# A change to a kernel

A Trainium2 kernel in Tile. Each change is traced through the code before it is run; then its result is given, and at the end why.

## The inputs

From the reference program:

~~~python
kernel_name = 'mk_prb_d2_jaxref_r4_6b225a'
~~~

The reference program's inputs, by name, type and shape:

~~~text
L0_attn_x: float32 [2, 2048, 256]
L0_attn_c_attn_w: float32 [256, 768]
L0_attn_c_attn_b: float32 [768]
L0_attn_c_proj_w: float32 [256, 256]
L0_attn_c_proj_b: float32 [256]
L0_ffn_ln_g: float32 [256]
L0_ffn_ln_b: float32 [256]
L0_ffn_abel_w: float32 [256, 256]
L0_ffn_abel_b: float32 [256]
L0_ffn_gate_w_moe: float32 [256, 8]
L0_ffn_gate_b_moe: float32 [8]
L0_ffn_w1: float32 [8, 256, 1024]
L0_ffn_b1: float32 [8, 1024]
L0_ffn_w2: float32 [8, 1024, 256]
L0_ffn_b2: float32 [8, 256]
L0_ffn_gens: float32 [3, 256, 256]
L0_ffn_mix_w: float32 [512, 1]
L0_ffn_mix_b: float32 [1]
L1_attn_in_proj_w: float32 [1024, 256]
L1_attn_conv_w: float32 [512, 1, 4]
L1_attn_conv_b: float32 [512]
L1_attn_x_proj_w: float32 [48, 512]
L1_attn_dt_proj_w: float32 [512, 16]
L1_attn_dt_proj_b: float32 [512]
L1_attn_A_log: float32 [512, 16]
L1_attn_D: float32 [512]
L1_attn_out_proj_w: float32 [256, 512]
L1_ffn_weight: float32 [256, 256]
L1_ffn_alpha: float32 [1]
L1_ffn_bias: float32 [256]
~~~

## The kernel

This version passes the check below. Parts that the changes do not touch are left out, as marked.

~~~python
from contextlib import ExitStack
import numpy as np
import concourse.bass as bass
import concourse.tile as tile
from concourse import mybir
from concourse.masks import make_identity
from concourse._compat import with_exitstack
F32 = mybir.dt.float32
AF = mybir.ActivationFunctionType
ALU = mybir.AluOpType
AX = mybir.AxisListType
PSUM = bass.MemoryType.PSUM
DRAM = bass.MemoryType.DRAM
P = 128
B = 2
S = 2048
D = 256
NT = B * S // P
TPB = S // P
CH = 512
H = 16
HS = 16
NG = 4
E = 8
# ... lines 25 to 30 left out
DI = 512
NB = DI // P
DS = 16
DC = 4
DR = 16
# ... lines 36 to 39 left out
SQUARINGS = 18
# ... lines 41 to 43 left out
def _place(table, sizes):
    at = 0
# ... lines 46 to 80 left out
def tile_model(ctx: ExitStack, tc: tile.TileContext, t, out):
    nc = tc.nc
    const = ctx.enter_context(tc.tile_pool(name="const", bufs=1))
# ... lines 84 to 87 left out
    def col(name):
        a, z = _COLS[name]
        return cols[:, a:z]
    def row(name):
        a, z = _ROWS[name]
        return rows[:, a:z]
    ident = const.tile([P, P], F32, name="ident")
# ... lines 95 to 97 left out
    xa = const.tile([P, NT, D], F32, name="xa")
# ... lines 99 to 105 left out
    def stats_of(pool, src, n, name):
        st = pool.tile([P, n, 6], F32, tag="st", name=f"st_{name}")
        mv = pool.tile([P, n, 2], F32, tag="mv", name=f"mv_{name}")
# ... lines 109 to 120 left out
    out_tiles = out.rearrange("(n p) d -> p n d", p=P)
    QT = CH // P
    NCH = NT // QT
    with ExitStack() as c0:
# ... lines 125 to 131 left out
        with tc.tile_pool(name="x1", bufs=1) as x1p:
            xn1T = x1p.tile([P, 2, B * S], F32, name="xn1T")
            with tc.tile_pool(name="pa", bufs=2) as pa, tc.tile_pool(
                name="pa_w", bufs=1
            ) as pa_w, tc.tile_pool(name="pa_ps", bufs=4, space=PSUM) as pa_ps, tc.tile_pool(
                name="pa_pg", bufs=1, space=PSUM
            ) as pa_pg, tc.tile_pool(name="pa_pa", bufs=3, space=PSUM) as pa_pa:
                for c in range(NCH):
                    xg = xa[:, c * QT : (c + 1) * QT, :]
# ... lines 141 to 148 left out
                for c in range(NCH):
                    xg = xa[:, c * QT : (c + 1) * QT, :]
                    mv = stats_of(pa, xg, QT, f"a{c}")
# ... lines 152 to 158 left out
                    for k in range(2):
# ... lines 160 to 167 left out
                        nc.scalar.activation(
# ... lines 169 to 171 left out
                            scale=col("ln_g")[:, k : k + 1],
                            bias=col("ln_b")[:, k : k + 1],
# ... lines 174 to 205 left out
                    nc.gpsimd.tensor_tensor(
                        xg, xg, row("b_proj").unsqueeze(1).to_broadcast([P, QT, D]), ALU.add
# ... lines 208 to 213 left out
                nc.vector.tensor_tensor(
                    lg, logits, row("gate_b").unsqueeze(1).to_broadcast([P, NT, E]), ALU.add
                )
            routes = route(tc, row, ones, lg, n2_d, x_d, keep, stage)
            attention(tc, t, col, row, ident, ones, xn1T, xa, rot)
        experts(tc, t, col, row, ident, xa, rot, ab_d, x_d, y_d, routes)
    state_space(tc, t, col, row, ident, ones, xa, out_tiles, stats_of, rstd_of)
def exponentials(tc, t, row, ident, ones, pool, ps_pool, rot):
# ... lines 222 to 224 left out
    for k in range(2):
        nc.gpsimd.tensor_copy(eye[:, k, k * P : (k + 1) * P], ident)
    def product(lt, r, name):
        ps = ps_pool.tile([P, 2, D], F32, tag="misc", name=name)
        for m in range(2):
            for k in range(2):
                nc.tensor.matmul(
                    ps[:, m, :],
                    lhsT=lt[:, k, m * P : (m + 1) * P],
                    rhs=r[:, k, :],
                    start=(k == 0),
                    stop=(k == 1),
                )
        return ps
    def transposed(r, tag, bufs, name):
        ps = ps_pool.tile([P, 2, D], F32, tag="misc", name=f"{name}_ps")
        for m in range(2):
            for k in range(2):
                nc.tensor.transpose(
                    ps[:, k, m * P : (m + 1) * P], r[:, m, k * P : (k + 1) * P], ident
                )
        rt = pool.tile([P, 2, D], F32, tag=tag, bufs=bufs, name=name)
        nc.scalar.copy(rt, ps)
        return rt
    left = None
    for g in range(3):
        a = pool.tile([P, 2, D], F32, tag="ga", bufs=1, name=f"ga{g}")
        nc.sync.dma_start(a, t["gens"][g])
        at = pool.tile([P, 2, D], F32, tag="gat", bufs=1, name=f"gat{g}")
        nc.sync.dma_start(at, t["gens_t"][g])
        ab = pool.tile([P, 2, D], F32, tag="r", bufs=2, name=f"ab{g}")
        nc.scalar.activation(ab, a, AF.Abs)
        ps = ps_pool.tile([P, 2, D], F32, tag="misc", name=f"nrm{g}")
# ... lines 258 to 261 left out
        yield
        on = pool.tile([P, SQUARINGS], F32, tag="on", bufs=1, name=f"on{g}")
        nc.vector.tensor_scalar(on, row("thr"), norm, None, ALU.is_lt)
# ... lines 265 to 268 left out
        scale = down[:, SQUARINGS - 1 : SQUARINGS]
# ... lines 270 to 276 left out
        yield
        nc.vector.tensor_scalar(at, at, scale, None, ALU.mult)
        nc.vector.tensor_scalar(a, a, scale, 1.0 / TERMS, ALU.mult, ALU.mult)
        r = pool.tile([P, 2, D], F32, tag="r", bufs=2, name=f"r{g}")
        nc.vector.tensor_tensor(r, a, eye, ALU.add)
        yield
        for k in range(TERMS - 1, 0, -1):
            ps = product(at, r, f"h{g}_{k}")
            r = pool.tile([P, 2, D], F32, tag="r", bufs=2, name=f"r{g}_{k}")
            nc.vector.scalar_tensor_tensor(r, ps, 1.0 / k, eye, ALU.mult, ALU.add)
            yield
        rt = transposed(r, "rt", 1, f"rt{g}")
        yield
        for i in range(SQUARINGS):
            j = SQUARINGS - 1 - i
            ps = product(rt, r, f"q{g}_{i}")
            keep = pool.tile([P, 2, D], F32, tag="ga", bufs=1, name=f"keep{g}_{i}")
            nc.scalar.activation(keep, r, AF.Copy, scale=off[:, j : j + 1])
            r = pool.tile([P, 2, D], F32, tag="r", bufs=2, name=f"r{g}_q{i}")
            nc.vector.scalar_tensor_tensor(r, ps, on[:, j : j + 1], keep, ALU.mult, ALU.add)
            yield
            if i < SQUARINGS - 1:
                rt = transposed(r, "rt", 1, f"rt{g}_{i}")
                yield
        if g == 0:
            left = transposed(r, "left", 1, "left0")
        elif g == 1:
            ps = product(r, left, "left1_ps")
            left = pool.tile([P, 2, D], F32, tag="left", bufs=1, name="left1")
            nc.scalar.copy(left, ps)
        else:
            ps = product(left, r, "rot_ps")
            nc.scalar.copy(rot, ps)
        yield
def attention(tc, t, col, row, ident, ones, xn1T, xa, rot):
    nc = tc.nc
    NJ = S // CH
    QT = CH // P
    HC = CH // 2
    BF = mybir.dt.bfloat16
    with ExitStack() as ctx:
        w = ctx.enter_context(tc.tile_pool(name="at_w", bufs=1))
        qk = ctx.enter_context(tc.tile_pool(name="at_qk", bufs=3))
        vp = ctx.enter_context(tc.tile_pool(name="at_v", bufs=2))
        pp = ctx.enter_context(tc.tile_pool(name="at_p", bufs=3))
        sm = ctx.enter_context(tc.tile_pool(name="at_s", bufs=2))
        ex = ctx.enter_context(tc.tile_pool(name="at_e", bufs=1))
        ps_s = ctx.enter_context(tc.tile_pool(name="at_ps", bufs=3, space=PSUM))
        ps_v = ctx.enter_context(tc.tile_pool(name="at_pv", bufs=1, space=PSUM))
        ps_m = ctx.enter_context(tc.tile_pool(name="at_pm", bufs=1, space=PSUM))
        wq = w.tile([P, 2, NG, P], F32, name="wq")
        nc.sync.dma_start(wq, t["wq"])
        wk = w.tile([P, 2, NG, P], F32, name="wk")
        nc.sync.dma_start(wk, t["wk"])
# ... lines 331 to 340 left out
        nc.gpsimd.tensor_copy(identb, ident)
        masks = []
        for step, name in ((1, "mask_qk"), (-1, "mask_kq")):
# ... lines 344 to 354 left out
            masks.append(mask)
# ... lines 356 to 358 left out
        for i in range(2):
            pl = w.tile([P, QT, NG, 32], F32, name=f"place{i}")
            nc.gpsimd.memset(pl, 0.0)
            places.append(pl)
        def project(b, g):
            u = f"{b}_{g}"
            qT = qk.tile([P, S], F32, tag="qT", name=f"qT_{u}")
            kT = qk.tile([P, S], F32, tag="kT", name=f"kT_{u}")
            made = {"qT": qT, "kT": kT}
            def steps():
                for c in range(NJ // 2):
                    for dst, wt, bias in ((qT, wq, "bq"), (kT, wk, "bk")):
                        ps = ps_s.tile([P, 2, CH], F32, tag="sc", name=f"{bias}_{u}_{c}")
                        for h in range(2):
                            at = b * S + (2 * c + h) * CH
                            for k in range(2):
                                nc.tensor.matmul(
                                    ps[:, h, :],
                                    lhsT=wt[:, k, g, :],
                                    rhs=xn1T[:, k, at : at + CH],
                                    start=(k == 0),
                                    stop=(k == 1),
                                )
                        nc.scalar.activation(
                            dst[:, 2 * c * CH : (2 * c + 2) * CH],
                            ps.rearrange("p h c -> p (h c)"),
                            AF.Identity,
                            bias=col(bias)[:, g : g + 1],
                        )
                        yield
            return made, steps()
        def project_v(b, g, made):
            u = f"{b}_{g}"
            v = made["v"] = vp.tile([P, TPB, NG, 32], F32, tag="v", name=f"v_{u}")
# ... lines 393 to 395 left out
            for i in range(TPB):
                at = b * S + i * P
                for k in range(2):
                    nc.tensor.matmul(
                        ps[:, i],
                        lhsT=xn1T[:, k, at : at + P],
# ... lines 402 to 405 left out
            bv = row("bv")[:, g * GW : (g + 1) * GW].rearrange("p (j i) -> p j i", i=HS)
            for j in range(NG):
                nc.vector.tensor_tensor(
                    v[:, :, j, 0:HS],
                    ps[:, :, j * HS : (j + 1) * HS],
                    bv[:, j : j + 1, :].to_broadcast([P, TPB, HS]),
                    ALU.add,
                )
        def maxima(b, g, made):
            qT, kT = made["qT"], made["kT"]
            for j in range(NJ):
                u = f"{b}_{g}_{j}"
                best = sm.tile([P, QT, NG, NJ], F32, tag="best", name=f"best_{u}")
                for i in range(QT):
                    qs = slice(j * CH + i * P, j * CH + (i + 1) * P)
                    for c in range(j + 1):
                        n = CH if c < j else (i + 1) * P
                        for pr in range(2):
                            ps = ps_s.tile([P, 2, CH], F32, tag="sc", name=f"m_{u}_{i}_{c}_{pr}")
# ... lines 425 to 445 left out
                            if (i, c, pr) == (QT - 1, j, 1):
# ... lines 447 to 450 left out
                                pt = ps_m.tile([P, CH], F32, tag="misc", name=f"mt_{u}")
                                for q in range(QT):
                                    nc.tensor.transpose(
                                        pt[:, q * P : (q + 1) * P],
                                        pl[:, q].rearrange("p j i -> p (j i)"),
                                        ident,
                                    )
                                js = slice(j * CH, (j + 1) * CH)
                                nc.vector.tensor_tensor(qT[:, js], qT[:, js], pt, ALU.add)
                            yield
        def attend(b, g, made, attn):
            qT, kT, v = made["qT"], made["kT"], made["v"]
# ... lines 463 to 476 left out
            def finish(j, pv):
                u = f"{b}_{g}_{j}"
                raw = sm.tile([P, 2, HC], F32, tag="raw", bufs=1, name=f"raw_{u}")
                nc.scalar.copy(raw, pv)
                tr = ps_m.tile([P, 2, 2, 2, 2, 32], F32, tag="misc", name=f"tr_{u}")
                for pr in range(2):
                    for k in range(2):
                        nc.tensor.transpose(
                            tr[:, pr, k].rearrange("p h f i -> p (h f i)"),
                            raw[:, pr, k * P : (k + 1) * P],
                            ident,
# ... lines 488 to 490 left out
                for pr in range(2):
                    for f in range(2):
                        n0 = 2 * f
                        c0 = (g * NG + 2 * pr) * HS
                        nc.vector.tensor_tensor(
                            attn[j][:, n0 : n0 + 2, c0 : c0 + 2 * HS].rearrange("p k (h i) -> p k h i", i=HS),
                            tr[:, pr, :, :, f, 0:HS],
                            inv[:, pr, :, :, f].unsqueeze(3).to_broadcast([P, 2, 2, HS]),
# ... lines 499 to 501 left out
            for j in range(NJ):
                if g == 0:
                    attn[j] = vp.tile([P, QT, D], F32, tag="attn", bufs=4, name=f"attn_{b}_{j}")
                pv = ps_v.tile([P, 2, HC], F32, tag="pv", name=f"pv_{b}_{g}_{j}")
                nc.tensor.matmul(
                    pv.rearrange("p a (b c) -> p (a b) c", c=P),
                    lhsT=zeros,
                    rhs=zeros.unsqueeze(1).to_broadcast([P, QT, P]),
# ... lines 510 to 512 left out
                for kb in range(QT * (j + 1)):
                    off = max(0, kb - QT * j) * P
                    for pr in (1, 0):
                        ps = ps_s.tile([P, 2, CH], F32, tag="sc", name=f"s_{b}_{g}_{j}_{kb}_{pr}")
                        pt = pp.tile([P, 2, CH], F32, tag="pt", name=f"p_{b}_{g}_{j}_{kb}_{pr}")
# ... lines 518 to 535 left out
                        nc.scalar.activation(
                            pt[:, :, off:CH], ps[:, :, off:CH], AF.Exp, scale=float(HS) ** -0.5
# ... lines 538 to 541 left out
                        yield
# ... lines 543 to 545 left out
                if g == NG - 1:
                    done.append(output(b, j, attn[j]))
        def output(b, j, attn):
            aT = sm.tile([P, 2, CH], F32, tag="aT", bufs=1, name=f"aT_{b}_{j}")
            for k in range(2):
                ps = ps_m.tile([P, CH], F32, tag="misc", name=f"aTp_{b}_{j}_{k}")
                for i in range(QT):
                    nc.tensor.transpose(
                        ps[:, i * P : (i + 1) * P], attn[:, i, k * P : (k + 1) * P], ident
                    )
                nc.scalar.copy(aT[:, k, :], ps)
                yield
            for c in range(2):
                po = ps_m.tile([P, 2, D], F32, tag="misc", name=f"po_{b}_{j}_{c}")
                for i in range(2):
                    at = (2 * c + i) * P
                    for k in range(2):
                        nc.tensor.matmul(
                            po[:, i, :],
                            lhsT=aT[:, k, at : at + P],
# ... lines 566 to 569 left out
                n0 = b * TPB + j * QT + 2 * c
                nc.vector.tensor_tensor(xa[:, n0 : n0 + 2, :], xa[:, n0 : n0 + 2, :], po, ALU.add)
                yield
        groups = [(b, g) for b in range(B) for g in range(NG)]
        rotate = exponentials(tc, t, row, ident, ones, ex, ps_m, rot)
        n_units = 2 * QT * NJ * (NJ + 1) // 2
        rot_every = len(groups) * n_units // (3 * (5 + TERMS - 1 + 2 * SQUARINGS))
        made, attn, done = {}, {}, []
        made[0], steps = project(*groups[0])
        for _ in steps:
            pass
        tick = 0
        for s in range(len(groups) + 1):
            ahead, first, second = iter(()), iter(()), iter(())
            if s + 1 < len(groups):
                made[s + 1], ahead = project(*groups[s + 1])
            if s < len(groups):
                first = maxima(*groups[s], made[s])
            if s > 0:
                second = attend(*groups[s - 1], made[s - 1], attn)
            if s < len(groups):
                project_v(*groups[s], made[s])
            for i in range(n_units):
                next(first, None)
                next(second, None)
                if i % (n_units // 6) == n_units // 12:
                    next(ahead, None)
                tick += 1
                if tick % rot_every == 0:
                    next(rotate, None)
                elif done and tick % rot_every == 1 and next(done[0], done) is done:
                    done.pop(0)
            for x in (first, second, ahead):
                for _ in x:
                    pass
        for x in (*done, rotate):
            for _ in x:
                pass
def route(tc, row, ones, lg, n2_d, x_d, keep, stage):
    nc = tc.nc
    full = [P, NT, E]
    wts = keep.tile([P, TOP, NT], F32, name="wts")
    slots = keep.tile([P, TOP, NT], mybir.dt.int32, name="slots")
    wrow = keep.tile([P, MT], mybir.dt.int32, name="wrow")
    who = keep.tile([P, MT], F32, name="who")
    with tc.tile_pool(name="rt", bufs=1) as gp, tc.tile_pool(name="rt_ps", bufs=1, space=PSUM) as pp:
        iota = row("iota").unsqueeze(1).to_broadcast(full)
        late = gp.tile([P, E], F32, name="late")
        nc.vector.tensor_scalar(late, row("iota"), float(E), None, ALU.add)
        late = late.unsqueeze(1).to_broadcast(full)
        tmp = gp.tile(full, F32, name="tmp")
        best, picks = [], []
        for i in range(TOP):
            m = gp.tile([P, NT], F32, name=f"best{i}")
            nc.vector.tensor_reduce(m, lg, AX.X, ALU.max)
            nc.vector.tensor_tensor(tmp, lg, m.unsqueeze(2).to_broadcast(full), ALU.is_equal)
            nc.vector.tensor_scalar(tmp, tmp, -float(E), None, ALU.mult)
            nc.vector.tensor_tensor(tmp, tmp, late, ALU.add)
            at = gp.tile([P, NT], F32, name=f"at{i}")
            nc.vector.tensor_reduce(at, tmp, AX.X, ALU.min)
            pick = gp.tile(full, F32, name=f"pick{i}")
            nc.vector.tensor_tensor(pick, iota, at.unsqueeze(2).to_broadcast(full), ALU.is_equal)
            best.append(m)
            picks.append(pick)
# ... lines 634 to 636 left out
        both = gp.tile(full, F32, name="both")
# ... lines 638 to 649 left out
        rank = pp.tile(full, F32, name="rank")
# ... lines 651 to 657 left out
        tot = pp.tile(full, F32, name="tot")
# ... lines 659 to 673 left out
        for i in range(KT // E):
            nc.vector.tensor_scalar(
                steps[:, i * E : (i + 1) * E], row("iota"), float(SL), float(i * E * SL), ALU.mult, ALU.add
            )
        over = gp.tile([P, E, KT], F32, name="over")
        nc.vector.tensor_tensor(
            over,
            upto[:, :, NT - 1 : NT].to_broadcast([P, E, KT]),
            steps.unsqueeze(1).to_broadcast([P, E, KT]),
            ALU.is_gt,
        )
        tiles = gp.tile([P, E], F32, name="tiles")
# ... lines 686 to 689 left out
        nc.vector.tensor_tensor(base, ends, tiles, ALU.subtract)
        nc.vector.tensor_scalar(base, base, float(SL), None, ALU.mult)
        place = gp.tile(full, F32, name="place")
        nc.vector.tensor_tensor(place, upto.rearrange("p e n -> p n e"), tot, ALU.subtract)
        nc.vector.tensor_tensor(place, place, rank, ALU.add)
        nc.vector.tensor_tensor(place, place, base.unsqueeze(1).to_broadcast(full), ALU.add)
        for i in range(TOP):
            nc.vector.tensor_tensor(tmp, place, picks[i], ALU.mult)
            at = gp.tile([P, NT], F32, name=f"slot{i}")
            nc.vector.tensor_reduce(at, tmp, AX.X, ALU.add)
            nc.vector.tensor_copy(slots[:, i, :], at)
# ... lines 701 to 703 left out
        nc.vector.tensor_tensor(
            past,
            ends[:, 0 : E - 1].unsqueeze(1).to_broadcast([P, MT, E - 1]),
            num.unsqueeze(2).to_broadcast([P, MT, E - 1]),
# ... lines 708 to 716 left out
        nc.vector.tensor_tensor(w2nd, best[1], best[0], ALU.subtract)
        nc.scalar.activation(w2nd, w2nd, AF.Exp)
# ... lines 719 to 721 left out
        for i in range(TOP):
            nc.vector.tensor_tensor(
                picks[i], picks[i], wts[:, i, :].unsqueeze(2).to_broadcast(full), ALU.mult
# ... lines 725 to 727 left out
    for n0 in range(0, NT, W):
        rows = stage.tile([P, W, D], F32, tag="rows", name=f"rows_{n0}")
        nc.sync.dma_start(rows, n2_d[:, n0 : n0 + W, :])
        for w in range(W):
            for i in range(TOP):
                nc.gpsimd.indirect_dma_start(
                    out=x_d[:, :],
                    out_offset=bass.IndirectOffsetOnAxis(
                        ap=slots[:, i, n0 + w : n0 + w + 1], axis=0
# ... lines 737 to 741 left out
def experts(tc, t, col, row, ident, xa, rot, ab_d, x_d, y_d, routes):
    nc = tc.nc
    wd, wts, slots, wrow, who = routes
    with ExitStack() as ctx:
        mp = ctx.enter_context(tc.tile_pool(name="mo", bufs=1))
# ... lines 747 to 750 left out
        nc.vector.tensor_tensor(
            hot,
            who.unsqueeze(2).to_broadcast([P, MT, E]),
            row("iota").unsqueeze(1).to_broadcast([P, MT, E]),
            ALU.is_equal,
        )
        b1 = col("b1").rearrange("p (e f) -> p f e", f=NF)
        part = mp.tile([P, MT, E], F32, name="part")
        for f in range(NF):
            nc.vector.tensor_tensor(
                part, hot, b1[:, f : f + 1, :].to_broadcast([P, MT, E]), ALU.mult
            )
            nc.vector.tensor_reduce(b1s[:, :, f], part, AX.X, ALU.add)
        with ExitStack() as c1:
            wp = c1.enter_context(tc.tile_pool(name="mo_w", bufs=3))
            hp = c1.enter_context(tc.tile_pool(name="mo_h", bufs=2))
            ps_x = c1.enter_context(tc.tile_pool(name="mo_px", bufs=2, space=PSUM))
            ps_h = c1.enter_context(tc.tile_pool(name="mo_ph", bufs=4, space=PSUM))
            ps_o = c1.enter_context(tc.tile_pool(name="mo_po", bufs=2, space=PSUM))
            w1v = t["w1"].rearrange("e p k f -> (e p) (k f)")
            w2v = t["w2"].rearrange("e p f d -> (e p) (f d)")
            for i in range(MT):
# ... lines 773 to 781 left out
                xg = hp.tile([P, 2, D], F32, tag="xg", name=f"xg_{i}")
                nc.sync.dma_start(
                    xg, x_d[i * SL : (i + 1) * SL, :].rearrange("(h p) d -> p h d", p=P)
                )
                px = ps_x.tile([P, 2, SL], F32, tag="x", name=f"px_{i}")
                for k in range(2):
                    for h in range(2):
                        nc.tensor.transpose(
                            px[:, k, h * P : (h + 1) * P], xg[:, h, k * P : (k + 1) * P], ident
                        )
                xT = hp.tile([P, 2, SL], F32, tag="xT", name=f"xT_{i}")
                for k in range(2):
                    nc.vector.tensor_scalar(
                        xT[:, k, :],
                        px[:, k, :],
                        col("ln_g")[:, k : k + 1],
                        col("ln_b")[:, k : k + 1],
# ... lines 799 to 802 left out
                for f in range(NF):
                    ph = ps_h.tile([P, SL], F32, tag="h", name=f"h_{i}_{f}")
# ... lines 805 to 812 left out
                    nc.scalar.activation(hT[:, f, :], ph, AF.Gelu, bias=b1s[:, i, f : f + 1])
# ... lines 814 to 828 left out
        with ExitStack() as c2:
            gp = c2.enter_context(tc.tile_pool(name="mo_y", bufs=4))
            fp = c2.enter_context(tc.tile_pool(name="mo_f", bufs=2))
            ps_f = c2.enter_context(tc.tile_pool(name="mo_pf", bufs=5, space=PSUM))
            ps_t = c2.enter_context(tc.tile_pool(name="mo_pt", bufs=3, space=PSUM))
            pb = ps_t.tile([P, 2, E], F32, tag="t", name="b2T_ps")
            for k in range(2):
                nc.tensor.transpose(pb[:, k, :], b2[:, k * P : (k + 1) * P], ident[0:E, 0:E])
# ... lines 837 to 844 left out
            for n0 in range(0, NT, W):
                ys = []
                for i in range(TOP):
                    y = gp.tile([P, W, D], F32, tag="y", name=f"y_{n0}_{i}")
                    for w in range(W):
                        nc.gpsimd.indirect_dma_start(
# ... lines 851 to 853 left out
                            in_offset=bass.IndirectOffsetOnAxis(
                                ap=slots[:, i, n0 + w : n0 + w + 1], axis=0
                            ),
                        )
                    ys.append(y)
                mo = fp.tile([P, W, D], F32, tag="mo", name=f"mo_{n0}")
                for w in range(W):
                    nc.scalar.activation(
                        mo[:, w, :], ys[0][:, w, :], AF.Copy, scale=wts[:, 0, n0 + w : n0 + w + 1]
                    )
                    nc.vector.scalar_tensor_tensor(
                        mo[:, w, :],
                        ys[1][:, w, :],
                        wts[:, 1, n0 + w : n0 + w + 1],
# ... lines 868 to 871 left out
                moT = fp.tile([P, 2, W * P], F32, tag="moT", name=f"moT_{n0}")
                for k in range(2):
                    pt = ps_t.tile([P, W * P], F32, tag="t", name=f"moT_{n0}_{k}")
                    for w in range(W):
                        nc.tensor.transpose(
                            pt[:, w * P : (w + 1) * P], mo[:, w, k * P : (k + 1) * P], ident
                        )
                    nc.scalar.copy(moT[:, k, :], pt)
                pw = ps_t.tile([E, W * P], F32, tag="t", name=f"wT_{n0}")
                for w in range(W):
                    nc.tensor.transpose(pw[:, w * P : (w + 1) * P], wd[:, n0 + w, :], ident)
                wT = fp.tile([E, W * P], F32, tag="wT", name=f"wTs_{n0}")
                nc.vector.tensor_copy(wT, pw)
                both = fp.tile([P, W, 2, D], F32, tag="both", name=f"both_{n0}")
                nc.sync.dma_start(both[:, :, 0, :], ab_d[:, n0 : n0 + W, :])
                for c in range(W // 2):
                    pn = ps_f.tile([P, 2, D], F32, tag="f", name=f"pn_{n0}_{c}")
# ... lines 889 to 892 left out
                                pn[:, i, :],
                                lhsT=moT[:, k, w * P : (w + 1) * P],
                                rhs=rot[:, k, :],
                                start=(k == 0),
                                stop=False,
                            )
                        nc.tensor.matmul(
                            pn[:, i, :], lhsT=wT[:, w * P : (w + 1) * P], rhs=b2r, start=False, stop=True
                        )
                    nc.vector.tensor_copy(both[:, 2 * c : 2 * c + 2, 1, :], pn)
                mixed = fp.tile([P, W, 2 * D], F32, tag="mixed", name=f"mixed_{n0}")
                nc.vector.tensor_tensor(
                    mixed,
                    both.rearrange("p w s d -> p w (s d)"),
                    row("mix_w").unsqueeze(1).to_broadcast([P, W, 2 * D]),
                    ALU.mult,
                )
                g = fp.tile([P, W], F32, tag="g", name=f"g_{n0}")
                nc.vector.tensor_reduce(g, mixed, AX.X, ALU.add)
                nc.scalar.activation(g, g, AF.Sigmoid, bias=row("mix_b"))
                diff = fp.tile([P, W, D], F32, tag="diff", name=f"diff_{n0}")
                nc.gpsimd.tensor_tensor(diff, both[:, :, 1, :], both[:, :, 0, :], ALU.subtract)
                nc.vector.tensor_tensor(diff, diff, g.unsqueeze(2).to_broadcast([P, W, D]), ALU.mult)
                nc.gpsimd.tensor_tensor(diff, diff, both[:, :, 0, :], ALU.add)
                nc.vector.tensor_tensor(xa[:, n0 : n0 + W, :], xa[:, n0 : n0 + W, :], diff, ALU.add)
def state_space(tc, t, col, row, ident, ones, xa, out_tiles, stats_of, rstd_of):
    nc = tc.nc
# ... lines 920 to 934 stand in the diff
        nc.sync.dma_start(w_x, t["x_proj"])
        w_dt = w.tile([DR, DI], F32, name="w_dt")
        nc.sync.dma_start(w_dt, t["dt_proj"])
        w_out = w.tile([P, NB, D], F32, name="w_out")
        nc.sync.dma_start(w_out, t["out_proj"])
# ... lines 940 to 946 stand in the diff
        part = w.tile([P, 1], F32, name="part")
        nc.vector.tensor_reduce(part, tern, AX.XY, ALU.add)
        ps = ps_m.tile([P, 1], F32, tag="mm", name="absum")
        nc.tensor.matmul(ps, lhsT=ones, rhs=part, start=True, stop=True)
        lim = w.tile([P, 2], F32, name="lim")
        nc.vector.tensor_scalar(lim[:, 0:1], ps, 1.0 / (D * D), 0.7, ALU.mult, ALU.mult)
        nc.vector.tensor_scalar(lim[:, 1:2], lim[:, 0:1], -1.0, None, ALU.mult)
        nc.vector.tensor_scalar(tern, wt, lim[:, 0:1], None, ALU.is_gt)
# ... lines 955 to 961 stand in the diff
            xg = xa[:, c * QT : (c + 1) * QT, :]
            for i in range(QT):
                nc.vector.bn_stats(st[:, i, :], xg[:, i, :])
                nc.vector.bn_aggr(mv[:, i, :], st[:, i, :])
            r = w.tile([P, QT], F32, name=f"r3_{c}")
# ... lines 967 to 973 stand in the diff
            cr = w.tile([P, DS, NB], F32, name=f"carry{b}")
            nc.gpsimd.memset(cr, 0.0)
            carry.append(cr)
# ... lines 977 to 1127 stand in the diff
def _columns(v):
    return np.ascontiguousarray(v.reshape(-1, P).T)
def _layout(i):
    f = {k: np.ascontiguousarray(v) for k, v in i.items()}
    dt = f["L0_attn_x"].dtype
    a = {"x": f["L0_attn_x"].reshape(B * S, D)}
    qkv, qkv_b = f["L0_attn_c_attn_w"], f["L0_attn_c_attn_b"]
    def spread(w):
        o = np.zeros((w.shape[0], NG, NG, 32), dt)
        o[..., :HS] = w.reshape(-1, NG, NG, HS)
        return o.reshape(-1, NG * P)
    a["wq"] = _blocks(spread(qkv[:, :D])).reshape(P, 2, NG, P)
    a["wk"] = _blocks(spread(qkv[:, D : 2 * D])).reshape(P, 2, NG, P)
    a["wv"] = _blocks(qkv[:, 2 * D :])
    a["w_proj"] = _blocks(np.ascontiguousarray(spread(np.ascontiguousarray(f["L0_attn_c_proj_w"].T)).T))
    bk = spread(qkv_b[None, D : 2 * D]).reshape(NG, NG, 32)
    bk[:, :, HS] = 1.0
    a["abel_w"] = _blocks(f["L0_ffn_abel_w"])
    a["gate_w"] = _blocks(f["L0_ffn_gate_w_moe"])
    a["w1"] = np.ascontiguousarray(f["L0_ffn_w1"].reshape(E, 2, P, DF).transpose(0, 2, 1, 3))
    a["w2"] = np.ascontiguousarray(f["L0_ffn_w2"].reshape(E, NF, P, D).transpose(0, 2, 1, 3))
    a["b2"] = f["L0_ffn_b2"]
    gens = f["L0_ffn_gens"]
    a["gens"] = np.ascontiguousarray(gens.reshape(3, 2, P, D).transpose(0, 2, 1, 3))
    a["gens_t"] = np.ascontiguousarray(gens.transpose(0, 2, 1).reshape(3, 2, P, D).transpose(0, 2, 1, 3))
    a["in_proj"] = _blocks(f["L1_attn_in_proj_w"].T)
    a["x_proj"] = _blocks(f["L1_attn_x_proj_w"].T)
    a["dt_proj"] = np.ascontiguousarray(f["L1_attn_dt_proj_w"].T)
    a["out_proj"] = _blocks(f["L1_attn_out_proj_w"].T)
    a["weight"] = _blocks(f["L1_ffn_weight"].T)
    cols = {
# ... lines 1159 to 1163 left out
        "conv_w": _blocks(f["L1_attn_conv_w"].reshape(DI, DC)).reshape(P, -1),
        "conv_b": _columns(f["L1_attn_conv_b"]),
        "dt_b": _columns(f["L1_attn_dt_proj_b"]),
# ... lines 1167 to 1169 left out
    rows = {
# ... lines 1171 to 1176 left out
        "bias": f["L1_ffn_bias"],
# ... lines 1178 to 1184 left out
def kernel(**inputs):
# ... lines 1186 to 1193 left out
    out = nc.dram_tensor("out_x", (B * S, D), F32, kind="ExternalOutput").ap()
# ... lines 1195 to 1197 left out
    return r.results[0]["out_x"].reshape(B, S, D)
~~~

## The check

Each version is built for the chip and then run in the instruction-level simulator with its race detector on. The run must end, and the outputs must be finite and agree with the reference within bounds. A version can fail by a data race, a semaphore race, a deadlock, NaN or inf, wrong values, a read of memory that it has not written, or a refusal by the build. The simulator fills memory that was never written with NaN and refuses most reads of bytes that still belong to an earlier tile. Tile gives a tile its slot at its first write; tiles of one tag take their slots in the order in which the code first writes them, while other ready work may be reordered; a deadlock over slots is found when the kernel is built.

## Change 1, to the kernel above

~~~diff
--- before.py
+++ after.py
@@ -920,15 +920,18 @@
     NC = S // CH
     QT = CH // P
     NPER = 2
+    full = [P, NB, CH]
     with ExitStack() as ctx:
         w = ctx.enter_context(tc.tile_pool(name="ss_w", bufs=1))
         one = ctx.enter_context(tc.tile_pool(name="ss_1", bufs=1))
         two = ctx.enter_context(tc.tile_pool(name="ss_2", bufs=2))
-        bcp = ctx.enter_context(tc.tile_pool(name="ss_bc", bufs=2))
-        wk = ctx.enter_context(tc.tile_pool(name="ss_k", bufs=5))
+        bcp = ctx.enter_context(tc.tile_pool(name="ss_bc", bufs=3))
+        wk = ctx.enter_context(tc.tile_pool(name="ss_k", bufs=2))
         dr = ctx.enter_context(tc.tile_pool(name="ss_d", bufs=2, space=DRAM))
         ps_y = ctx.enter_context(tc.tile_pool(name="ss_py", bufs=1, space=PSUM))
-        ps_m = ctx.enter_context(tc.tile_pool(name="ss_pm", bufs=4, space=PSUM))
+        ps_a = ctx.enter_context(tc.tile_pool(name="ss_pa", bufs=2, space=PSUM))
+        ps_b = ctx.enter_context(tc.tile_pool(name="ss_pb", bufs=1, space=PSUM))
+        ps_m = ctx.enter_context(tc.tile_pool(name="ss_pm", bufs=1, space=PSUM))
         w_in = w.tile([P, 2, 2 * DI], F32, name="w_in")
         nc.sync.dma_start(w_in, t["in_proj"])
         w_x = w.tile([P, NB, DR + 2 * DS], F32, name="w_x")
@@ -940,7 +943,10 @@
         a_neg = w.tile([P, NB * DS], F32, name="a_neg")
         nc.scalar.activation(a_neg, col("a_log"), AF.Exp)
         nc.vector.tensor_scalar(a_neg, a_neg, -1.0, None, ALU.mult)
-        wt = w.tile([P, 2, D], F32, name="wt")
+        taps = w.tile([P, NB * DC, P], F32, name="taps")
+        for k in range(NB * DC):
+            nc.vector.tensor_scalar(taps[:, k, :], ident, col("conv_w")[:, k : k + 1], None, ALU.mult)
+        wt = one.tile([P, 2, D], F32, tag="k", name="wt")
         nc.sync.dma_start(wt, t["weight"])
         tern = w.tile([P, 2, D], F32, name="tern")
         nc.scalar.activation(tern, wt, AF.Abs)
@@ -955,7 +961,7 @@
         nc.vector.tensor_scalar(wt, wt, lim[:, 1:2], None, ALU.is_lt)
         nc.vector.tensor_tensor(tern, tern, wt, ALU.subtract)
         nc.vector.tensor_scalar(tern, tern, row("alpha"), None, ALU.mult)
-        mvs, rs = [], []
+        nms, rs = [], []
         for c in range(NT // QT):
             mv = w.tile([P, QT, 2], F32, name=f"mv3_{c}")
             st = one.tile([P, QT, 6], F32, tag="st", bufs=2, name=f"st3_{c}")
@@ -967,7 +973,9 @@
             nc.vector.tensor_scalar(r, mv[:, :, 1], EPS, None, ALU.add)
             nc.scalar.activation(r, r, AF.Sqrt)
             nc.vector.reciprocal(r, r)
-            mvs.append(mv)
+            nm = w.tile([P, QT], F32, name=f"nm3_{c}")
+            nc.vector.scalar_tensor_tensor(nm, mv[:, :, 0], -1.0, r, ALU.mult, ALU.mult)
+            nms.append(nm)
             rs.append(r)
         carry, tail = [], []
         for b in range(B):
@@ -977,151 +985,208 @@
             tl = w.tile([P, NB, DC - 1], F32, name=f"tail{b}")
             nc.gpsimd.memset(tl, 0.0)
             tail.append(tl)
-        def work(name):
-            return wk.tile([P, NB, CH], F32, tag="wk", name=name)
-        for c in range(NC):
-            for b in range(B):
-                u = f"{b}_{c}"
-                g = b * NC + c
-                n0 = g * QT
-                xg = xa[:, n0 : n0 + QT, :]
-                n3 = one.tile([P, QT, D], F32, tag="n3", name=f"n3_{u}")
+        def project(m, xnT, name):
+            ps = ps_m.tile([P, CH], F32, tag="mm", name=name)
+            for k in range(2):
+                nc.tensor.matmul(
+                    ps,
+                    lhsT=w_in[:, k, m * P : (m + 1) * P],
+                    rhs=xnT[:, k, :],
+                    start=(k == 0),
+                    stop=(k == 1),
+                )
+            return ps
+        def before(c, b, m_):
+            u = f"{b}_{c}"
+            g = b * NC + c
+            n0 = g * QT
+            xg = xa[:, n0 : n0 + QT, :]
+            n3 = one.tile([P, QT, D], F32, tag="k", name=f"n3_{u}")
+            for i in range(QT):
+                nc.scalar.activation(
+                    n3[:, i, :],
+                    xg[:, i, :],
+                    AF.Identity,
+                    scale=rs[g][:, i : i + 1],
+                    bias=nms[g][:, i : i + 1],
+                )
+            nc.gpsimd.tensor_tensor(
+                xg, xg, row("bias").unsqueeze(1).to_broadcast([P, QT, D]), ALU.add
+            )
+            yield
+            xnT = m_["xnT"] = two.tile([P, 2, CH], F32, tag="xnT", name=f"xnT_{u}")
+            for k in range(2):
+                ps = ps_m.tile([P, CH], F32, tag="mm", name=f"tr_{u}_{k}")
                 for i in range(QT):
-                    nc.vector.tensor_scalar(
-                        n3[:, i, :],
-                        xg[:, i, :],
-                        mvs[g][:, i, 0:1],
-                        rs[g][:, i : i + 1],
-                        ALU.subtract,
-                        ALU.mult,
+                    nc.tensor.transpose(
+                        ps[:, i * P : (i + 1) * P], n3[:, i, k * P : (k + 1) * P], ident
                     )
-                nc.gpsimd.tensor_tensor(
-                    xg, xg, row("bias").unsqueeze(1).to_broadcast([P, QT, D]), ALU.add
-                )
-                xnT = two.tile([P, 2, CH], F32, tag="xnT", name=f"xnT_{u}")
-                for k in range(2):
-                    ps = ps_m.tile([P, CH], F32, tag="mm", name=f"tr_{u}_{k}")
-                    for i in range(QT):
-                        nc.tensor.transpose(
-                            ps[:, i * P : (i + 1) * P], n3[:, i, k * P : (k + 1) * P], ident
-                        )
-                    nc.scalar.copy(xnT[:, k, :], ps)
-                xr = one.tile([P, NB, CH + DC - 1], F32, tag="xr", name=f"xr_{u}")
-                nc.gpsimd.tensor_copy(xr[:, :, 0 : DC - 1], tail[b])
-                zs = two.tile([P, NB, CH], F32, tag="zs", name=f"zs_{u}")
-                for m in range(2 * NB):
-                    ps = ps_m.tile([P, CH], F32, tag="mm", name=f"in_{u}_{m}")
+                nc.scalar.copy(xnT[:, k, :], ps)
+                yield
+            xr = one.tile([P, NB, CH + DC - 1], F32, tag="xr", name=f"xr_{u}")
+            nc.gpsimd.tensor_copy(xr[:, :, 0 : DC - 1], tail[b])
+            for m in range(NB):
+                nc.scalar.copy(xr[:, m, DC - 1 :], project(m, xnT, f"in_{u}_{m}"))
+                yield
+            xs = m_["xs"] = two.tile(full, F32, tag="xs", name=f"xs_{u}")
+            for m in range(NB):
+                ps = ps_m.tile([P, CH], F32, tag="mm", name=f"cv_{u}_{m}")
+                for k in range(DC):
+                    nc.tensor.matmul(
+                        ps,
+                        lhsT=taps[:, m * DC + k, :],
+                        rhs=xr[:, m, k : k + CH],
+                        start=(k == 0),
+                        stop=(k == DC - 1),
+                    )
+                nc.scalar.activation(xs[:, m, :], ps, AF.Identity, bias=col("conv_b")[:, m : m + 1])
+                yield
+            nc.gpsimd.tensor_copy(tail[b], xr[:, :, CH:])
+            nc.scalar.activation(xs, xs, AF.Silu)
+            yield
+            ps = ps_m.tile([DR + 2 * DS, CH], F32, tag="mm", name=f"xp_{u}")
+            for m in range(NB):
+                nc.tensor.matmul(
+                    ps, lhsT=w_x[:, m, :], rhs=xs[:, m, :], start=(m == 0), stop=(m == NB - 1)
+                )
+            xp = m_["xp"] = two.tile([DR + 2 * DS, CH], F32, tag="xp", name=f"xp_sb_{u}")
+            nc.scalar.copy(xp, ps)
+            c_d = m_["c_d"] = dr.tile([DS, CH], F32, tag="c_d", name=f"c_d_{u}")
+            nc.sync.dma_start(c_d, xp[DR + DS :, :])
+            yield
+            dt = m_["dt"] = two.tile(full, F32, tag="dt", name=f"dt_{u}")
+            for m in range(NB):
+                ps = ps_m.tile([P, CH], F32, tag="mm", name=f"dt_{u}_{m}")
+                nc.tensor.matmul(
+                    ps, lhsT=w_dt[:, m * P : (m + 1) * P], rhs=xp[0:DR, :], start=True, stop=True
+                )
+                nc.scalar.activation(
+                    dt[:, m, :], ps, AF.Identity, bias=col("dt_b")[:, m : m + 1]
+                )
+                yield
+            dx = m_["dx"] = two.tile(full, F32, tag="dx", name=f"dx_{u}")
+            s1, s2 = dx, one.tile(full, F32, tag="k", name=f"s2_{u}")
+            nc.scalar.activation(s1, dt, AF.Abs)
+            nc.scalar.activation(s1, s1, AF.Exp, scale=-1.0)
+            nc.scalar.activation(s2, s1, AF.Identity, bias=1.0)
+            yield
+            nc.vector.scalar_tensor_tensor(s1, s2, 1.0, s1, ALU.subtract, ALU.subtract)
+            nc.scalar.activation(s2, s2, AF.Ln)
+            yield
+            nc.gpsimd.tensor_tensor(s2, s2, s1, ALU.subtract)
+            yield
+            nc.vector.scalar_tensor_tensor(dt, dt, 0.0, s2, ALU.max, ALU.add)
+            yield
+            nc.gpsimd.tensor_tensor(dx, dt, xs, ALU.mult)
+            yield
+        def after(c, b, m_, y, zs):
+            u = f"{b}_{c}"
+            n0 = (b * NC + c) * QT
+            xs, xnT = m_["xs"], m_["xnT"]
+            for m in range(NB):
+                nc.vector.scalar_tensor_tensor(
+                    xs[:, m, :], xs[:, m, :], col("d")[:, m : m + 1], y[:, m, :], ALU.mult, ALU.add
+                )
+            yield
+            nc.gpsimd.tensor_tensor(zs, xs, zs, ALU.mult)
+            yield
+            yield
+            for h in range(2):
+                ps = ps_m.tile([P, 2, D], F32, tag="mm", name=f"out_{u}_{h}")
+                for i in range(2):
+                    ts = slice((2 * h + i) * P, (2 * h + i + 1) * P)
                     for k in range(2):
                         nc.tensor.matmul(
-                            ps,
-                            lhsT=w_in[:, k, m * P : (m + 1) * P],
-                            rhs=xnT[:, k, :],
-                            start=(k == 0),
-                            stop=(k == 1),
-                        )
-                    if m < NB:
-                        nc.scalar.copy(xr[:, m, DC - 1 :], ps)
-                    else:
-                        nc.scalar.activation(zs[:, m - NB, :], ps, AF.Silu)
-                cv = work(f"cv_{u}")
-                for m in range(NB):
-                    cw = col("conv_w")[:, m * DC : (m + 1) * DC]
-                    nc.vector.tensor_scalar(
-                        cv[:, m, :],
-                        xr[:, m, 0:CH],
-                        cw[:, 0:1],
-                        col("conv_b")[:, m : m + 1],
-                        ALU.mult,
-                        ALU.add,
-                    )
-                    for k in range(1, DC):
-                        nc.vector.scalar_tensor_tensor(
-                            cv[:, m, :], xr[:, m, k : k + CH], cw[:, k : k + 1], cv[:, m, :], ALU.mult, ALU.add
-                        )
-                nc.gpsimd.tensor_copy(tail[b], xr[:, :, CH:])
-                xs = two.tile([P, NB, CH], F32, tag="xs", name=f"xs_{u}")
-                nc.scalar.activation(xs, cv, AF.Silu)
-                ps = ps_m.tile([DR + 2 * DS, CH], F32, tag="mm", name=f"xp_{u}")
+                            ps[:, i, :], lhsT=xnT[:, k, ts], rhs=tern[:, k, :], start=(k == 0), stop=False
+                        )
+                    for m in range(NB):
+                        nc.tensor.matmul(
+                            ps[:, i, :],
+                            lhsT=zs[:, m, ts],
+                            rhs=w_out[:, m, :],
+                            start=False,
+                            stop=(m == NB - 1),
+                        )
+                yield
+                ns = slice(n0 + 2 * h, n0 + 2 * h + 2)
+                nc.vector.tensor_tensor(xa[:, ns, :], xa[:, ns, :], ps, ALU.add)
+                yield
+            nc.sync.dma_start(out_tiles[:, n0 : n0 + QT, :], xa[:, n0 : n0 + QT, :])
+        def gate(u, m_, zs):
+            for m in range(NB):
+                nc.scalar.copy(zs[:, m, :], project(NB + m, m_["xnT"], f"z_{u}_{m}"))
+                yield
+            nc.scalar.activation(zs, zs, AF.Silu)
+            yield
+        units = [(c, b) for c in range(NC) for b in range(B)]
+        made = {}
+        for _ in before(*units[0], made):
+            pass
+        outputs = iter(())
+        for at, (c, b) in enumerate(units):
+            m_ = made
+            made, upcoming = {}, iter(())
+            if at + 1 < len(units):
+                upcoming = before(*units[at + 1], made)
+            u = f"{b}_{c}"
+            dt, dx, xp = m_["dt"], m_["dx"], m_["xp"]
+            def product(n):
+                bb = ps_b.tile([P, CH], F32, tag="b", name=f"bb_{u}_{n}")
+                nc.tensor.matmul(
+                    bb,
+                    lhsT=ident[0 : DR + DS, DR + n : DR + n + 1].to_broadcast([DR + DS, P]),
+                    rhs=xp[0 : DR + DS, :],
+                    start=True,
+                    stop=True,
+                )
+                uh = wk.tile(full, F32, tag="uh", name=f"uh_{u}_{n}")
+                nc.vector.tensor_tensor(uh, dx, bb.unsqueeze(1).to_broadcast(full), ALU.mult)
+                return uh
+            def summed(y, n, hh):
                 for m in range(NB):
                     nc.tensor.matmul(
-                        ps, lhsT=w_x[:, m, :], rhs=xs[:, m, :], start=(m == 0), stop=(m == NB - 1)
+                        y[:, m, :], lhsT=ident, rhs=hh[:, m, :], start=(n == 0), stop=(n == DS - 1)
                     )
-                xp = two.tile([DR + 2 * DS, CH], F32, tag="xp", name=f"xp_sb_{u}")
-                nc.vector.tensor_copy(xp, ps)
-                bc_d = dr.tile([2 * DS, CH], F32, tag="bc_d", name=f"bc_d_{u}")
-                nc.sync.dma_start(bc_d, xp[DR:, :])
-                dt = two.tile([P, NB, CH], F32, tag="dt", name=f"dt_{u}")
+            bc = last = y = zs = None
+            gating = iter(())
+            uh = product(0)
+            for n in range(DS):
+                if n % NPER == 0:
+                    bc = bcp.tile([P, NPER, CH], F32, tag="bc", name=f"bc_{u}_{n}")
+                    nc.sync.dma_start(bc, m_["c_d"][n : n + NPER, :].partition_broadcast(P))
+                hh = wk.tile(full, F32, tag="hh", bufs=3, name=f"hh_{u}_{n}")
                 for m in range(NB):
-                    ps = ps_m.tile([P, CH], F32, tag="mm", name=f"dt_{u}_{m}")
-                    nc.tensor.matmul(
-                        ps, lhsT=w_dt[:, m * P : (m + 1) * P], rhs=xp[0:DR, :], start=True, stop=True
+                    k = m * DS + n
+                    da = ps_a.tile([P, CH], F32, tag="da", name=f"da_{u}_{n}_{m}")
+                    nc.scalar.activation(da, dt[:, m, :], AF.Exp, scale=a_neg[:, k : k + 1])
+                    nc.vector.tensor_tensor_scan(
+                        hh[:, m, :], da, uh[:, m, :], carry[b][:, n, m : m + 1], ALU.mult, ALU.add
                     )
-                    nc.scalar.activation(
-                        dt[:, m, :], ps, AF.Identity, bias=col("dt_b")[:, m : m + 1]
-                    )
-                s1, s2 = work(f"s1_{u}"), work(f"s2_{u}")
-                nc.vector.scalar_tensor_tensor(s1, dt, -1.0, dt, ALU.mult, ALU.max)
-                nc.scalar.activation(s1, s1, AF.Exp, scale=-1.0)
-                nc.vector.tensor_scalar(s2, s1, 1.0, None, ALU.add)
-                nc.vector.scalar_tensor_tensor(s1, s2, 1.0, s1, ALU.subtract, ALU.subtract)
-                nc.scalar.activation(s2, s2, AF.Ln)
-                nc.vector.tensor_tensor(s2, s2, s1, ALU.subtract)
-                nc.vector.scalar_tensor_tensor(dt, dt, 0.0, s2, ALU.max, ALU.add)
-                dx = two.tile([P, NB, CH], F32, tag="dx", name=f"dx_{u}")
-                nc.gpsimd.tensor_tensor(dx, dt, xs, ALU.mult)
-                y = ps_y.tile([P, NB, CH], F32, tag="y", name=f"y_{u}")
-                bc = None
-                for n in range(DS):
-                    if n % NPER == 0:
-                        bc = bcp.tile([P, 2, NPER, CH], F32, tag="bc", name=f"bc_{u}_{n}")
-                        nc.sync.dma_start(
-                            bc,
-                            bc_d.rearrange("(s n) c -> s n c", s=2)[:, n : n + NPER, :].partition_broadcast(P),
-                        )
-                    i = n % NPER
-                    full = [P, NB, CH]
-                    da, uh = work(f"da_{u}_{n}"), work(f"uh_{u}_{n}")
-                    for m in range(NB):
-                        nc.scalar.activation(
-                            da[:, m, :], dt[:, m, :], AF.Exp, scale=a_neg[:, m * DS + n : m * DS + n + 1]
-                        )
-                    nc.vector.tensor_tensor(uh, dx, bc[:, 0, i : i + 1, :].to_broadcast(full), ALU.mult)
-                    hh = work(f"hh_{u}_{n}")
-                    for m in range(NB):
-                        nc.vector.tensor_tensor_scan(
-                            hh[:, m, :], da[:, m, :], uh[:, m, :], carry[b][:, n, m : m + 1], ALU.mult, ALU.add
-                        )
-                    nc.scalar.copy(carry[b][:, n, :], hh[:, :, CH - 1])
-                    nc.gpsimd.tensor_tensor(hh, hh, bc[:, 1, i : i + 1, :].to_broadcast(full), ALU.mult)
-                    for m in range(NB):
-                        nc.tensor.matmul(
-                            y[:, m, :], lhsT=ident, rhs=hh[:, m, :], start=(n == 0), stop=(n == DS - 1)
-                        )
-                yg = work(f"yg_{u}")
-                for m in range(NB):
-                    nc.vector.scalar_tensor_tensor(
-                        yg[:, m, :], xs[:, m, :], col("d")[:, m : m + 1], y[:, m, :], ALU.mult, ALU.add
-                    )
-                nc.gpsimd.tensor_tensor(yg, yg, zs, ALU.mult)
-                for h in range(2):
-                    ps = ps_m.tile([P, 2, D], F32, tag="mm", name=f"out_{u}_{h}")
-                    for i in range(2):
-                        at = slice((2 * h + i) * P, (2 * h + i + 1) * P)
-                        for k in range(2):
-                            nc.tensor.matmul(
-                                ps[:, i, :], lhsT=xnT[:, k, at], rhs=tern[:, k, :], start=(k == 0), stop=False
-                            )
-                        for m in range(NB):
-                            nc.tensor.matmul(
-                                ps[:, i, :],
-                                lhsT=yg[:, m, at],
-                                rhs=w_out[:, m, :],
-                                start=False,
-                                stop=(m == NB - 1),
-                            )
-                    ns = slice(n0 + 2 * h, n0 + 2 * h + 2)
-                    nc.vector.tensor_tensor(xa[:, ns, :], xa[:, ns, :], ps, ALU.add)
-                nc.sync.dma_start(out_tiles[:, n0 : n0 + QT, :], xg)
+                if n + 1 < DS:
+                    uh = product(n + 1)
+                nc.gpsimd.tensor_copy(carry[b][:, n, :], hh[:, :, CH - 1])
+                nc.gpsimd.tensor_tensor(
+                    hh, hh, bc[:, n % NPER : n % NPER + 1, :].to_broadcast(full), ALU.mult
+                )
+                next(outputs, None)
+                if n == 0:
+                    y = ps_y.tile(full, F32, tag="y", name=f"y_{u}")
+                else:
+                    summed(y, n - 1, last)
+                last = hh
+                if n == 8:
+                    zs = one.tile(full, F32, tag="zs", name=f"zs_{u}")
+                    gating = gate(u, m_, zs)
+                next(gating, None)
+                for _ in range(2):
+                    next(upcoming, None)
+            summed(y, DS - 1, last)
+            for x in (gating, upcoming):
+                for _ in x:
+                    pass
+            outputs = after(c, b, m_, y, zs)
+        for _ in outputs:
+            pass
 def _blocks(a):
     k, m = a.shape
     return np.ascontiguousarray(a.reshape(k // P, P, m).transpose(1, 0, 2))
~~~

### Trace

1. The diff in order.
 - `bcp` goes to 3 bufs and `wk` to 2. New PSUM pools `ps_a` (2) and `ps_b` (1) appear; `ps_m` drops from 4 bufs to 1.
 - `taps` is built from `ident` and `conv_w`; `wt` moves to `one`, tag "k".
 - `mvs` becomes `nms` (negative mean times r).
 - The loop body becomes generators: `before` (tags "k", "xnT", "xr", "xs", "xp", "c_d", "dt", "dx", and "mm" in PSUM), `after` (tag "mm", reads y, zs, xs, xnT) and `gate` (tag "mm", writes zs).
 - The main loop interleaves `before` of unit at+1, the scan of unit at, and `after` of unit at-1. B comes by matmul into "b", da lives in PSUM "da", and zs is single.

2. PSUM space. y is [128, 4, 512] F32, 8 KiB, four banks. "da" is 2 banks, "b" one, "mm" one. The sum is 8 of 8 banks, so it fits exactly.

3. SBUF change per partition. `two` loses zs (16 KiB). `bcp` goes from 2 x 8 KiB to 3 x 4 KiB, so it loses 4. `wk` stays at 40 KiB: uh 2 x 8, hh 3 x 8. `one` gains zs 8 and replaces n3 (4) by "k" (8). taps adds 8, wt leaves w (2), nm adds 8 x 16 B of data, subject to slot padding. The net is about 2 KiB less, so no growth arises.

4. Convolution by matmul. `conv_w` is laid out `[P, NB, DC]`, so column m*DC+k matches `taps[:, m * DC + k, :]`. A diagonal lhsT against `xr[:, m, k : k + CH]` gives tap k times the shifted row; four accumulate with start at k=0 and stop at k=3. The bias comes in the activation. xr columns 0..2 come from tail, and 3.. from `project`, all written before the read. This closes as correct.

5. B by matmul. The lhsT is column DR+n of ident's first 32 partitions, broadcast to 128; it selects xp row 16+n, which is B's row n. C comes from `xp[DR + DS :]`, rows 32..47, through `c_d`. For n=0, bc reads rows 0..1; for n=14, rows 14..15. In `uh`, one input is PSUM and one SBUF; in the scan, da is PSUM and uh is SBUF. The Trainium skill allows a VectorE instruction at most one PSUM tensor input, and each has one. GpSimd operands are hh, bc, carry, tail, xr, xg, row("bias"), xs, zs, dx, dt, s1, s2: all SBUF.

6. Softplus and layer norm. s1 = exp(-|dt|), s2 = 1 + s1, then s1 = (s2 - 1) - s1, and s2 = ln(s2) - s1: the same formula as before. n3 = x*r - mean*r agrees with the old form. s1 aliases dx, later overwritten by dt*xs after its last read. The values look right.

7. Single "k" slot. Order in code: wt, n3_u0, s2_u0, n3_u1, s2_u1. n3's last readers are the transposes, emitted before s2's first write. No tile of the tag is needed after the next begins. Closed.

8. zs, bufs 1. zs_u is created at n == 8. Steps of `after(u-1)` are n=0 xs update, n=1 zs multiply, n=2 empty, n=3 matmuls h=0, n=4 add, n=5 matmuls h=1, n=6 add, n=7 DMA. All reads of the earlier zs are emitted by n=5, before n=8. Closed. y likewise: y_{u-1} is read at n=0, and y_u is first written at n=1 by `summed(y, 0, last)`.

9. xnT, bufs 2. Who holds it? `after` reads `m_["xnT"]` in the output matmuls. Trips by hand:
 - Before the loop: `before(u0)` writes xnT_0, slot 0.
 - at=0: `upcoming` is `before(u1)`, which writes xnT_1 in slot 1; `outputs` is empty. At its end `outputs = after(u0)`.
 - at=1: `upcoming` is `before(u2)`. At n=0 `next(outputs)` runs only the xs update of u0. Then two `next(upcoming)`: the first makes n3_u2; the second makes xnT_2, transposes into `tr_u2_0` (tag "mm") and emits `nc.scalar.copy(xnT[:, k, :], ps)`.
 xnT_2 is the third tile of a two-slot tag, so its first write needs xnT_0 released. Is xnT_0 finished by then? Its remaining readers are the `lhsT=xnT[:, k, ts]` matmuls of `after(u0)`, emitted at n=3 and n=5 of at=1.

10. Can those matmuls run ahead of the copy? They write `out_u0_0`, tag "mm", in `ps_m` with bufs=1. In code order `tr_u2_0` is written first (n=0), with further "mm" tiles after it, such as `tr_u2_1` and `in_u2_*` at n=1 and n=2, and only then `out_u0_0` at n=3. Tiles of one tag are first written in code order, so `tr_u2_0` takes the one bank first. It is released only after its reader, the copy to xnT_2. That copy waits for xnT_0, which waits for `out_u0_0` and `out_u0_1`, which wait for the "mm" bank. The cycle is closed: copy -> xnT_0 slot -> output matmul -> "mm" bank -> copy.

11. Does something break it? A second "mm" bank does not exist: `ps_m` was reduced to one. A third xnT slot does not exist: tag "xnT" takes the bufs=2 of `two`. The lazy generators do not help, since the emission order is fixed by the counts: `upcoming` advances twice at n=0, `outputs` reaches its matmuls at n=3. Reordering of other ready work cannot reverse two tiles of one tag.

12. Remaining tags in `two`. xs_u2 is first written at upcoming step 8, n=3; xs_0's last read is the zs multiply at n=1. dt_0, dx_0 and xp_0 have their last reads inside at=0. These close; only xnT lives until the output matmuls.

13. Weighing: arithmetic, operands and space close. The slot cycle of steps 9 and 10 does not depend on timing and appears at the second unit whatever the schedule. Since slots are assigned at build time, the forecast is that the build finds a deadlock.

Verdict before the run: it deadlocks (chance of passing: 5 in 100).

### Result

The version deadlocked.

~~~text
DeadlockException: Deadlock detected!
Tile xr_1_1_18032 (needed by I-18033, InstTensorCopy from kernel.py::1027) is waiting for a slot of tag 'xr' of pool 'ss_1' (bufs=1); all of that tag's slots are held by xr_0_1_17499.
Tile tr_0_1_1_17493 (needed by I-17494, InstMatmult from kernel.py::1021) is waiting for a slot of tag 'mm' of pool 'ss_pm' (bufs=1); all of that tag's slots are held by tr_0_1_0_17463.
Tile xnT_0_1_17462 (needed by I-17468, InstTensorCopy from kernel.py::1024) is waiting for a slot of tag 'xnT' of pool 'ss_2' (bufs=2); all of that tag's slots are held by xnT_0_0_16837, xnT_1_0_16959.
If the tiles on a line above must be live at the same time, raise bufs= for their tag or give some of them another tag.
  line 1260, in kernel: with tile.TileContext(nc) as tc:
~~~

## Trying a fix

Steps 9 and 10 found it: `tr_0_1_0` holds the one `mm` slot while its copy needs `xnT_0_1`, whose tag's two slots are held by `xnT_0_0` and `xnT_1_0`. The output matmuls must precede that copy; delaying `upcoming` supplies this without more SBUF or PSUM.

~~~diff
--- before.py
+++ after.py
@@ -1179,5 +1179,5 @@
                     gating = gate(u, m_, zs)
                 next(gating, None)
-                for _ in range(2):
+                for _ in range(2 if n >= 5 else 0):
                     next(upcoming, None)
             summed(y, DS - 1, last)
~~~

At n=5 `next(outputs, None)` emits the last readers of the old `xnT` before `upcoming` begins, so the `mm` order no longer closes the cycle. The 22 yields of `before` fit the 11 remaining trips. The add for `out_..._1` is emitted after later `mm` writes, but depends on none of them. Space is unchanged. A numerical or race fault hidden by the failed build is the main remaining risk. Chance of passing: 85 in 100.

The patched version passed the check.

The build's deadlock is gone and the values pass, which confirms the slot order; the patched version was not run on a chip. The patch cures the fault, since the emission order itself changes. It moves the steps of `before` out of n=0 to 4 in every unit that has a next one, including the first, where `outputs` is empty and nothing had to be awaited. A third slot for `xnT`, at 4 KiB more per partition, would break the cycle too; the printed lines do not show whether it fits.

## Why change 1 failed

The rule is that tiles of one tag are first written in code order, and a slot is free only after the last use of its earlier tile. So the instruction that last reads the oldest tile of a rotating tag must not write a tile of a second tag that stands behind one whose first write waits for the rotating tag, or behind ones that fill the second tag's slots and whose release waits for it. Before the change, each unit's output matmuls stood in the code before the next unit's `xnT`, and `ps_m` had 4 bufs.

On a chip. The build stops while the instructions are being ordered, so no program exists and nothing reaches a chip.

The trace in hindsight. Steps 9 and 10 decided it, and they hold. The PSUM sum is 4+2+1+1 = 8 banks. The SBUF change is -16-4+8+4+8-2, about -2 KiB, apart from the small `nm` tiles. The result settles step 11's question, whether anything breaks the cycle. A second `mm` bank, which step 11 misses, would not have broken it: `in_0_1_0` reads `xnT_0_1` and is also first written before `out_0_0_0`, so the order of the tag blocks the output matmuls whatever the number of banks. The message also lists `xr`, which the trace did not follow; it is a later backlog, and its line went away with the cycle. The failing version never ran the arithmetic of steps 4 to 6, since the build stopped; the patched version ran it and passed. No second fault showed.

To carry over. When a loop is turned into interleaved generators that share a tag, count how many units' tiles of each rotating tag are live at once, and check whether the last reader of the oldest one writes a tile of the shared tag that stands behind one blocked on the rotating tag.
